# A change to a kernel

A Trainium2 kernel in raw Bass. Each change is traced through the code before it is run; then its result is given, and at the end why.

## The inputs

The reference program's inputs, by name, type and shape:

~~~text
x: float32 [4, 1024, 256]
ctx_768: float32 [4, 64, 192]
L0_xattn_Wq1: float32 [256, 1024]
L0_xattn_Wk1: float32 [256, 1024]
L0_xattn_Wv1: float32 [256, 1024]
L0_xattn_Wo1: float32 [1024, 256]
L0_xattn_bo1: float32 [256]
L0_xattn_Wq2: float32 [256, 1024]
L0_xattn_Wk2: float32 [192, 1024]
L0_xattn_Wv2: float32 [192, 1024]
L0_xattn_Wo2: float32 [1024, 256]
L0_xattn_bo2: float32 [256]
L0_xattn_Wp: float32 [256, 2048]
L0_xattn_bp: float32 [2048]
L0_xattn_W2: float32 [1024, 256]
L0_xattn_b2: float32 [256]
L0_xattn_g1: float32 [256]
L0_xattn_be1: float32 [256]
L0_xattn_g2: float32 [256]
L0_xattn_be2: float32 [256]
L0_xattn_g3: float32 [256]
L0_xattn_be3: float32 [256]
~~~

## The kernel

This version passes the check below. Parts that the changes do not touch are left out, as marked.

~~~python
from collections import namedtuple
from contextlib import ExitStack
import concourse.bass as bass
from concourse import mybir
from concourse.alu_op_type import AluOpType as ALU
F32 = mybir.dt.float32
F32R = mybir.dt.float32r
ACT = mybir.ActivationFunctionType
AX = mybir.AxisListType
PART = 128
BANK = 512
EPS = 1e-5
SEMAPHORES = """
    x_loaded0 x_loaded1 cols_loaded ctx_loaded wkv2_loaded0 wkv2_loaded1 wqk_loaded wv_loaded wq2_loaded wo2_loaded
    wo1_loaded rows_loaded bp_loaded keys2_stored values2_stored keys2_loaded values2_loaded wp_loaded w2_loaded
    xf_loaded0 xf_loaded1 xf_loaded2 xf_loaded3 x1_stored x2_stored y_stored
    const padded wqk_split wv_split ffn_split probs_added bias_added bias3_added scaled2 keys2_lo
    ctx_turned ctx_product wq2_turned keys2_product values2_product ln_turned qk_projected v_projected first_scored
    max_turned scored attended summed out1_product scored2 turned2 out2_product up_product down_product
# ... lines 20 to 26 stand in the diff
    def __init__(self, engine):
        self.engine, self.seen = engine, {}
    def wait_ge(self, semaphore, value):
        if self.seen.get(semaphore.name, 0) < value:
            self.engine.wait_ge(semaphore, value)
            self.seen[semaphore.name] = value
def numbered(keys):
    return {key: i + 1 for i, key in enumerate(keys)}
def block_kernel(nc, x, ctx, Wq1, Wk1, Wv1, Wo1, bo1, Wq2, Wk2, Wv2, Wo2, bo2, Wp, bp, W2, b2,
                 g1, be1, g2, be2, g3, be3, out):
    B, N, DIM = x.shape
    M, CD = ctx.shape[1:]
    INNER = Wq1.shape[1]
    DH = 64
    HEADS = INNER // DH
    HB = HEADS // 2
    SCALE = DH ** -0.5
    FF = W2.shape[0]
    KT = DIM // PART
    PAIRS = HEADS // 2
    TILES = N // PART
    CHUNKS = N // BANK
    TPC = BANK // PART
# ... lines 50 to 52 left out
    GROUPS_B = PAIRS // 4
    GROUPS = B * GROUPS_B
    BC = PAIRS * CHUNKS
    NC = B * BC
# ... lines 57 to 61 left out
    NT = B * TILES
    ROUNDS = NC * TILES
    TERMS = ((0, 0), (0, 1), (1, 0))
    FIRST = ((0, 0),)
    stack = ExitStack()
    with stack:
# ... lines 68 to 78 left out
        rows = sb("rows", [PART, 3, DIM])
        xres = sb("xres", [PART, 2, TILES, DIM])
        hT = sb("hT", [PART, 2, KT, N], F32R)
        xn = sb("xn", [PART, TPC, DIM])
# ... lines 83 to 93 left out
        ones = sb("ones", [PART, DH])
        (oT, pT_first, vT, acc, qk1, sums, inv, qk0, shift, maxima, raw_qk, wqk, raw_v, wv, wo1, pT_more) = overlay(
            ("oT", [PRING, N], F32),
# ... lines 97 to 99 left out
            ("qk1", [4, N], F32R),
            ("sums", [BANK], F32),
            ("inv", [BANK], F32),
            ("qk0", [4, N], F32R),
# ... lines 104 to 108 left out
            ("wv", [2, KT, BANK], F32R),
            ("wo1", [PAIRS, DIM], F32),
            ("pT_more", [PROBS - 4, 2, BANK], F32))
        qk = (qk0, qk1)
        (wkv2, wq2, wq2T, kv2, _, wo2, keys2) = overlay(
            ("wkv2", [2, 2, INNER], F32),
            ("wq2", [KT, INNER], F32),
            ("wq2T", [PAIRS, DIM], F32),
            ("kv2", [2, PAIRS, B * M], F32),
            ("kv2_rest", [8 * BANK], F32),
            ("wo2", [PAIRS, DIM], F32),
            ("keys2", [B, KT, INNER], F32))
        (_, ctx_sb, ctxT) = overlay(
            ("before_ctx", [18 * N], F32),
            ("ctx_sb", [2, CD], F32),
# ... lines 124 to 155 stand in the diff
            ("probs2_kept", [N], F32),
            ("uT1", [2, FT, BANK], F32R),
            ("turned2_kept", [3 * BANK], F32),
            ("gate", [4, BANK], F32),
            ("valuesB_kept", [4, BANK], F32),
            ("u_full", [3, BANK], F32))
        uT = (uT0, uT1)
        xf = xres[:, :, :, :].rearrange("p a (c t) n -> p (a c) t n", t=TPC)
        SC = [ps(f"score{i}", [PART, 2 * BANK]) for i in range(2)]
        FS = ps("first_score", [PART, 2 * BANK])
        PV = ps("attn_out", [PART, BANK])
        PJ = ps("project", [PART, BANK])
        banks = {"S0a": SC[0][:, 0:BANK], "S0b": SC[0][:, BANK:], "S1a": SC[1][:, 0:BANK],
                 "S1b": SC[1][:, BANK:], "T0": FS[:, 0:BANK], "T1": FS[:, BANK:], "PV": PV[:, :], "PJ": PJ[:, :]}
        keys2_dram = nc.dram_tensor("keys2_all", (PART, B, KT * INNER), F32, kind="Internal").ap()
        values2_dram = nc.dram_tensor("values2_all", (PART, B // 2, PAIRS, 2, DIM), F32, kind="Internal").ap()
        x1_dram = nc.dram_tensor("x_middle1", (B - 1, PART, TILES, DIM), F32, kind="Internal").ap()
        x2_dram = nc.dram_tensor("x_middle2", (NCH // 2, PART, TPC, DIM), F32, kind="Internal").ap()
# ... lines 174 to 181 left out
        turn_of = {key: i for i, key in enumerate(TURNS)}
# ... lines 183 to 219 left out
        def first_pass(q):
            C = q // 2 + 1
            return [(C, 8 * (q % 2) + n) for n in range(8)] if C < NC else []
        def slot(q):
# ... lines 224 to 235 left out
            if w % 2 and q // 2 + 1 < NC:
# ... lines 237 to 248 left out
            if p % 4 == 3 and D + 1 < GROUPS:
# ... lines 250 to 252 left out
            return [(*job, f"T{n % 2}") for n, job in enumerate(jobs)] + [(*job, "PJ") for job in last]
        def quarters(q):
            C = q // 2 - 1
# ... lines 256 to 261 left out
        def _(e):
            need = Waits(e)
            free = dict.fromkeys(banks, ((s.const, 0),))
            first_used = [0]
            def bank_free(*names):
                for name in names:
                    for semaphore, value in free[name]:
                        need.wait_ge(semaphore, value)
            def turn_half(key, k, bank):
# ... lines 271 to 277 left out
                free[bank] = ((s.hT_lo, turned_by(key, k)),)
            def turn_norm(key, through=("T0", "T1")):
                for k, bank in enumerate(through):
# ... lines 281 to 284 left out
            def context_turn():
                for a in range(2):
                    for k, rows_k in ((0, PART), (1, CREST)):
                        bank = f"T{k}"
# ... lines 289 to 293 left out
                        free[bank] = ((s.ctx_copied, 2 * a + k + 1),)
            def context_product(n):
# ... lines 296 to 305 left out
                free[bank] = (ctx_there(n),)
            def turn_wq2():
                for k in range(KT):
                    for h in range(PAIRS // 4):
                        bank = f"T{(2 * k + h) % 2}"
# ... lines 311 to 317 left out
                        free[bank] = ((s.wq2T_in, 2 * k + h + 1),)
            def fold_keys(p):
# ... lines 320 to 322 left out
                for k in range(KT):
                    for head, bank in enumerate(fold_banks(p)):
                        r = slice(head * DH, (head + 1) * DH)
# ... lines 326 to 328 left out
                for semaphore, bank in zip((s.keys2_v, s.keys2_a), fold_banks(p)):
                    free[bank] = ((semaphore, p + 1),)
            def fold_values(n):
                half, b2 = divmod(n, B // 2)
                need.wait_ge(s.wo2_loaded, 16)
                bank_free(*fold_banks(n + PAIRS))
                for o in range(2):
                    p = 2 * half + o
                    need.wait_ge(*ctx_there(PAIRS + p))
                    for head, bank in enumerate(fold_banks(n + PAIRS)):
                        r = slice(head * DH, (head + 1) * DH)
                        last = e.matmul(banks[bank][:, o * DIM:(o + 1) * DIM], kv2[r, 1, p, b2 * PART:(b2 + 1) * PART],
                                        wo2[r, p, :], start=True, stop=True)
                last.then_inc(s.values2_product, 1)
                for semaphore, bank in zip((s.values2_v, s.values2_a), fold_banks(n + PAIRS)):
                    free[bank] = ((semaphore, n + 1),)
            def project_qk(P, u, bank="PJ"):
# ... lines 346 to 349 left out
                for i, (w, h) in enumerate(TERMS):
# ... lines 351 to 355 left out
                free[bank] = ((s.split_lo, qk_of[P, u]),)
            def project_v(D, jt, bank="PJ"):
# ... lines 358 to 360 left out
                for i, (h, w) in enumerate(TERMS):
# ... lines 362 to 364 left out
                last.then_inc(s.v_projected, 1)
                free[bank] = ((s.v_copied, TILES * D + jt + 1),)
            def first_score(C, i):
                P, c, t, half, head = C // CHUNKS, C % CHUNKS, i // 4, i // 2 % 2, i % 2
                n = 4 * TPC * C + i
                need.wait_ge(s.split_hi, qk_of[P, 2 + c])
                need.wait_ge(s.split_hi, qk_of[P, half])
                bank_free(f"T{head}")
                need.wait_ge(s.row_max, max(n - 1, 0))
                q0, r = c * BANK + t * PART, slice(head * DH, (head + 1) * DH)
                for m, (w, h) in enumerate(FIRST):
                    last = e.matmul(FS[:, head * BANK:(head + 1) * BANK], qk[P % 2][r, w, q0:q0 + PART],
                                    qk[P % 2][r, 2 + h, half * BANK:(half + 1) * BANK],
                                    start=(m == 0), stop=(m == len(FIRST) - 1))
                last.then_inc(s.first_scored, 1)
# ... lines 380 to 382 left out
            def turn_max(C, bank="PJ"):
# ... lines 384 to 389 left out
                free[bank] = ((s.shift_in, C + 1),)
            def score(R, part, head):
                C, jt = R // TILES, R % TILES
                P, c = C // CHUNKS, C % CHUNKS
                bank, r = SC[R % 2][:, head * BANK:(head + 1) * BANK], slice(head * DH, (head + 1) * DH)
                if part < len(TERMS):
# ... lines 396 to 398 left out
                    if part == 0:
                        bank_free(f"S{R % 2}" + "ab"[head])
                    h, w = TERMS[part]
                    queries, keys = slice(c * BANK, (c + 1) * BANK), slice(jt * PART, (jt + 1) * PART)
                    e.matmul(bank, qk[P % 2][r, 2 + h, keys], qk[P % 2][r, w, queries], start=(part == 0), stop=False)
                else:
                    need.wait_ge(s.shift_in, C + 1)
                    need.wait_ge(s.const, 8)
                    e.matmul(bank, pick[r, :], shift[r, C % 2, :], start=False, stop=True).then_inc(s.scored, 1)
                    free[f"S{R % 2}" + "ab"[head]] = ((s.exponential, R + 1),)
            def attend(R):
# ... lines 410 to 415 left out
                for head in range(2):
                    c0 = p * PART + head * DH
                    last = e.matmul(PV[head * DH:(head + 1) * DH, :], vT[:, v_slot(D, jt), c0:c0 + DH],
                                    p_tile(R)[:, head, :], start=(jt == 0), stop=(jt == TILES - 1))
                last.then_inc(s.attended, 1)
                if jt == TILES - 1:
                    free["PV"] = ((s.oT_written, C + 1),)
            def sum_keys(C, bank="PJ"):
# ... lines 424 to 426 left out
                for head in range(2):
                    last = e.matmul(banks[bank][head * DH:(head + 1) * DH, :], ones[:, :], acc[:, C % 2, head, :],
                                    start=True, stop=True)
                last.then_inc(s.summed, 1)
                free[bank] = ((s.sum_copied, C + 1),)
            def out1(b, t, bank="PJ"):
# ... lines 433 to 435 left out
                for p in range(PAIRS):
                    last = e.matmul(banks[bank][:, 0:DIM], oT[:, (PAIRS * b + p) % PRING, t * PART:(t + 1) * PART],
                                    wo1[:, p, :], start=(p == 0), stop=(p == PAIRS - 1))
                last.then_inc(s.out1_product, 1)
                free[bank] = ((s.x1_added, TILES * b + t + 1),)
# ... lines 441 to 454 left out
            def score2(i):
                j, half_n = i // TILES, i // TPC % 2
                for half in range(2):
                    bank = f"S{i % 2}" + "ab"[half]
                    normed((2, i // TPC))
                    need.wait_ge(s.keys2_hi, KT * (j + 1))
                    if j:
                        need.wait_ge(s.keys2_lo, KT * j)
                    else:
                        need.wait_ge(s.keys2_lo_v, KT)
                    bank_free(bank)
                    for n, (h, w) in enumerate(TERMS):
                        for k in range(KT):
                            last = e.matmul(banks[bank], hT[:, h, k, i % TILES * PART:(i % TILES + 1) * PART],
                                            keys_hl[j % 2][:, w, k, half * BANK:(half + 1) * BANK],
                                            start=(n == k == 0), stop=(n == 2 and k == KT - 1))
                    last.then_inc(s.scored2, 1)
                free[f"S{i % 2}a"] = ((s.exp2_first, i + 1),)
                free[f"S{i % 2}b"] = ((s.soft_sub, i + 1),)
            def turn2(i):
                for half in range(2):
                    bank = f"T{half}"
                    need.wait_ge(s.scaled2, i + 1)
                    bank_free(bank)
                    for j in range(4):
                        p = half * 4 + j
# ... lines 481 to 496 stand in the diff
                i = c * FT + f
                q, o = f * 4 // FT, f % (FT // 4) * PART
                for which, bank in ((1, ("S0a", "S1a")[f % 2]), (0, ("S0b", "S1b")[f % 2])):
                    normed((3, c))
                    need.wait_ge(s.ffn_split, 4 * (q + 1))
                    bank_free(bank)
                    for term, (w, h) in enumerate(TERMS):
                        for k in range(KT):
                            last = e.matmul(banks[bank], wp[q][:, w, k, which, o:o + PART],
                                            hT[:, h, k, (c % 2) * BANK:(c % 2 + 1) * BANK],
                                            start=(term == k == 0), stop=(term == 2 and k == KT - 1))
                    last.then_inc(s.up_product, 1)
                    free[bank] = ((s.gelu if which else s.gated, i + 1),)
            def ffn_down(c, j):
                bank = ("PV", "PJ")[j % 2]
                need.wait_ge(s.u_hi, FT * (c + 1))
# ... lines 513 to 515 left out
                for i, (o, h) in enumerate(TERMS):
                    for f in range(FT):
                        last = e.matmul(banks[bank][:, 0:DIM], uT[c % 2][:, o, f, j * PART:(j + 1) * PART],
                                        w2[:, h, f, :], start=(i == f == 0), stop=(i == 2 and f == FT - 1))
                last.then_inc(s.down_product, 1)
                free[bank] = ((s.y_added, TPC * c + j + 1),)
# ... lines 522 to 538 left out
            for q in range(SPELLS):
                passes, parts = first_pass(q), [0, 0]
                for n in range(20):
                    for head in range(2):
                        if n not in PASSES[head]:
                            score(4 * q + parts[head] // 4, parts[head] % 4, head)
                            parts[head] += 1
# ... lines 546 to 550 left out
                if q and q % 2 == 0:
                    pass_free()
                    sum_keys(q // 2 - 1, "T1")
# ... lines 554 to 559 left out
            for i in range(NT + 3):
# ... lines 561 to 572 left out
                if i == 0:
                    sum_keys(NC - 1, "T0")
# ... lines 575 to 585 left out
        def _(e):
# ... lines 587 to 602 left out
            def ln_rows(key, root, src, mv, rs, slots=range(TPC)):
                need.wait_ge(s.ln_rstd, root)
                need.wait_ge(s.ln_turned, KT * turn_of[key])
                for j in slots:
                    e.tensor_scalar(xn[:, j, :], src(j), mv[:, j, 0:1], rs[:, j:j + 1],
                                    ALU.subtract, ALU.mult).then_inc(s.ln_rows, 1)
# ... lines 609 to 620 left out
            def turn_half(key, k, bank):
                hi, lo = (hT[:, w, k, key[1] % 2 * BANK:(key[1] % 2 + 1) * BANK] for w in range(2))
# ... lines 623 to 631 left out
                e.tensor_tensor(lo, banks[bank], hi.bitcast(F32), ALU.subtract).then_inc(s.hT_lo, 1)
            def turn_norm(key, through=("T0", "T1")):
                for k, bank in enumerate(through):
                    turn_half(key, k, bank)
            def context_turn():
                bpt = PART // M
                for a in range(2):
                    for k, rows_k in ((0, PART), (1, CREST)):
                        need.wait_ge(s.ctx_turned, 2 * a + k + 1)
                        e.tensor_copy(ctxT[0:rows_k, k, a * bpt:(a + 1) * bpt, :],
                                      banks[f"T{k}"][0:rows_k, 0:PART].rearrange("p (b m) -> p b m", b=bpt)
# ... lines 643 to 648 left out
            def fold_keys(p):
                need.wait_ge(s.keys2_product, p + 1)
                need.wait_ge(s.ctx_product, 2 * PAIRS)
                e.tensor_scalar(keys2[:, :, :, p * PART:p * PART + DH],
                                banks[fold_banks(p)[0]].rearrange("p (k b m) -> p b k m", k=KT, b=B), SCALE, None, ALU.mult
                                ).then_inc(s.keys2_v, 1)
            def fold_values(n):
                half, b2 = divmod(n, B // 2)
                need.wait_ge(s.values2_product, n + 1)
                need.wait_ge(s.keys2_product, PAIRS)
                e.tensor_copy(values2[:, b2, 2 * half:2 * half + 2, 0, :],
                              banks[fold_banks(n + PAIRS)[0]].rearrange("p (o n) -> p o n", o=2)).then_inc(s.values2_v, 1)
            def split_qk(P, u, bank="PJ"):
# ... lines 662 to 664 left out
                hi, lo = (qk[P % 2][:, 2 * kind + w, span] for w in range(2))
                e.scalar_tensor_tensor(lo, banks[bank], SCALE if kind == 0 else 1.0, hi.bitcast(F32),
                                       ALU.mult, ALU.subtract).then_inc(s.split_lo, 1)
            def row_max(C, i):
                t, half, head = i // 4, i // 2 % 2, i % 2
                need.wait_ge(s.first_scored, 4 * TPC * C + i + 1)
                need.wait_ge(s.max_in, max(TPC * C + t - 1, 0))
                e.tensor_reduce(nmax[:, t % 2, half, head:head + 1], FS[:, head * BANK:(head + 1) * BANK], AX.X, ALU.max,
# ... lines 673 to 679 left out
            def invert_sums(C, quarter):
                part = slice(quarter * BANK // 4, (quarter + 1) * BANK // 4)
                need.wait_ge(s.sum_copied, C + 1)
                need.wait_ge(s.oT_scaled, C)
                e.reciprocal(inv[:, part], sums[:, part]).then_inc(s.sum_inverse, 1)
            def out1(b, t, bank="PJ"):
                need.wait_ge(s.out1_product, TILES * b + t + 1)
                need.wait_ge(s.bias_added, bias_of[1, TILES * b + t])
                e.tensor_tensor(xres[:, b % 2, t, :], banks[bank][:, 0:DIM], xres[:, b % 2, t, :], ALU.add
# ... lines 689 to 699 left out
            def split_keys(k, half):
                hi, lo = (keys_hl[0][:, w, k, half * BANK:(half + 1) * BANK] for w in range(2))
                need.wait_ge(s.keys2_hi, k + 1)
                last = e.tensor_tensor(lo, lo.bitcast(F32), hi.bitcast(F32), ALU.subtract)
                if half:
                    last.then_inc(s.keys2_lo_v, 1)
            def soften2(i):
                P3 = probs[i % 3][:, :].rearrange("p (h m) -> p h m", h=HEADS)
                need.wait_ge(s.exp2, i + 1)
                e.tensor_reduce(lsum2[:, i % 2, HB:], P3[:, HB:], AX.X, ALU.add).then_inc(s.soft_sum, 1)
                need.wait_ge(s.soft_sum, i + 1)
                need.wait_ge(s.scaled2, max(i - 1, 0))
                e.reciprocal(rsum2[:, i % 2, :], lsum2[:, i % 2, :]).then_inc(s.soft_inverse, 1)
            def exponential2(i):
                s3 = SC[i % 2][:, :].rearrange("p (h m) -> p h m", h=HEADS)
                P3 = probs[i % 3][:, :].rearrange("p (h m) -> p h m", h=HEADS)
                nm = nmax2[:, i % 2, :]
                need.wait_ge(s.scored2, 2 * i + 2)
                if i >= 2:
                    need.wait_ge(s.exp2, i - 1)
                    need.wait_ge(s.soft_sub, i - 1)
                e.tensor_reduce(nm, s3, AX.X, ALU.max, negate=True).then_inc(s.soft_max, 1)
                if i % TPC in (2, 3) and CHUNKS <= i // TPC + 1 < NCH:
                    turn_half((2, i // TPC + 1), i % TPC - 2, ("PJ", "PV")[i % 2])
                need.wait_ge(s.soft_max, i + 1)
                need.wait_ge(s.turned2, 2 * (i - 2) if i >= 3 else 0)
                need.wait_ge(s.max_turned, NC)
                if i == 2:
                    need.wait_ge(s.oT_scaled, NC)
# ... lines 729 to 738 stand in the diff
                rows_of = xf[:, i // TPC % 4, i % TPC, :]
                e.tensor_tensor(rows_of, banks[("PJ", "PV")[i % 2]][:, 0:DIM], rows_of, ALU.add
                                ).then_inc(s.x2_added, 1)
                need.wait_ge(s.x2_added, i + 1)
                ln_stats(rows_of, mv3[:, i, :], (3, i))
            def ffn_up(c, f):
                i = c * FT + f
                need.wait_ge(s.up_product, 2 * i + 2)
                need.wait_ge(s.gelu, i + 1)
                need.wait_ge(s.u_hi, i - 2 if i >= 3 else 0)
                need.wait_ge(s.u_lo, i - 2 if i >= 3 else 0)
                e.scalar_tensor_tensor(u_full[:, i % 3, :], banks[("S0b", "S1b")[f % 2]], bp_col[:, f:f + 1],
                                       gate[:, i % 4, :], ALU.add, ALU.mult).then_inc(s.gated, 1)
                need.wait_ge(s.u_hi, i + 1)
                need.wait_ge(s.gated, i + 1)
                need.wait_ge(s.down_product, TPC * (c - 1) if c >= 2 else 0)
                e.tensor_tensor(uT[c % 2][:, 1, f, :], u_full[:, i % 3, :], uT[c % 2][:, 0, f, :].bitcast(F32),
                                ALU.subtract).then_inc(s.u_lo, 1)
            def ffn_down(c, j):
                need.wait_ge(s.down_product, TPC * c + j + 1)
                need.wait_ge(s.bias3_added, c + 1)
                e.tensor_tensor(xf[:, c % 4, j, :], banks[("PV", "PJ")[j % 2]][:, 0:DIM], xf[:, c % 4, j, :],
# ... lines 761 to 806 left out
            for i in range(NT + 3):
# ... lines 808 to 819 left out
                if i == 1:
                    for quarter in range(4):
                        invert_sums(NC - 1, quarter)
# ... lines 823 to 844 left out
        def _(e):
# ... lines 846 to 870 left out
            def hT_free(key):
                norm, i = key
                if norm == 1 and i >= CHUNKS:
                    b = i // CHUNKS
                    need.wait_ge(s.qk_projected, qk_of[PAIRS * b - 1, 2 + i % CHUNKS])
                    need.wait_ge(s.v_projected, GROUPS_B * TILES * b)
                elif norm == 2 and i < CHUNKS:
                    need.wait_ge(s.qk_projected, qk_of[PAIRS * B - 1, 2 + i])
                    need.wait_ge(s.v_projected, GROUPS * TILES)
# ... lines 880 to 896 left out
            def turn_norm(key, through=("T0", "T1")):
                for k, bank in enumerate(through):
                    turn_half(key, k, bank)
            def context_product(n):
                if n % 2:
                    need.wait_ge(s.ctx_product, n + 1)
                    e.copy(kv2[:, n // PAIRS, n % PAIRS, :], banks[CTX_BANKS[n % 6]][:, 0:B * M]).then_inc(s.kv2_a, 1)
            def turn_wq2():
                for k in range(KT):
                    for h in range(PAIRS // 4):
                        need.wait_ge(s.wq2_turned, 2 * k + h + 1)
                        e.copy(wq2T[:, 4 * h:4 * h + 4, k * PART:(k + 1) * PART],
                               banks[f"T{(2 * k + h) % 2}"].rearrange("p (j n) -> p j n", j=4)).then_inc(s.wq2T_in, 1)
            def fold_keys(p):
                need.wait_ge(s.keys2_product, p + 1)
                need.wait_ge(s.ctx_product, 2 * PAIRS)
                e.activation(keys2[:, :, :, p * PART + DH:(p + 1) * PART],
                             banks[fold_banks(p)[1]].rearrange("p (k b m) -> p b k m", k=KT, b=B), ACT.Copy, scale=SCALE
                             ).then_inc(s.keys2_a, 1)
            def fold_values(n):
                half, b2 = divmod(n, B // 2)
                need.wait_ge(s.values2_product, n + 1)
                need.wait_ge(s.keys2_product, PAIRS)
                e.copy(values2[:, b2, 2 * half:2 * half + 2, 1, :],
                       banks[fold_banks(n + PAIRS)[1]].rearrange("p (o n) -> p o n", o=2)).then_inc(s.values2_a, 1)
            def split_qk(P, u, bank="PJ"):
                kind, c = (1 if u < 2 else 0), u % 2
                need.wait_ge(s.qk_projected, qk_of[P, u])
                if P >= 2:
                    need.wait_ge(s.scored, 4 * TILES * (P - 1))
# ... lines 927 to 930 left out
            def copy_v(D, jt, bank="PJ"):
                n = TILES * D + jt
                need.wait_ge(s.v_projected, n + 1)
# ... lines 934 to 936 left out
                if n >= VRING:
                    D0, jt0 = divmod(n - VRING, TILES)
                    need.wait_ge(s.attended, (4 * CHUNKS * (D0 + 1) - 1) * TILES + jt0 + 1)
                e.copy(vT[:, v_slot(D, jt), :], banks[bank]).then_inc(s.v_copied, 1)
            def copy_shift(C, bank="PJ"):
                need.wait_ge(s.max_turned, C + 1)
                need.wait_ge(s.scored, max(2 * TILES * (C - 1), 0))
                e.copy(shift[:, C % 2, :], banks[bank]).then_inc(s.shift_in, 1)
            def exponential(R):
                need.wait_ge(s.scored, 2 * R + 2)
                need.wait_ge(s.values2_product, PAIRS // 2 * (B // 2))
                if R >= PROBS:
                    before = R - PROBS
                    need.wait_ge(s.attended, before + 1)
# ... lines 951 to 953 left out
            def write_oT(C):
                P, c = C // CHUNKS, C % CHUNKS
                need.wait_ge(s.attended, TILES * (C + 1))
                need.wait_ge(s.values2_stored, 16)
                if P >= PRING:
                    b = (P - PRING) // PAIRS
                    need.wait_ge(s.out1_product, TILES * b + TPC * (c + 1))
                e.copy(oT[:, P % PRING, c * BANK:(c + 1) * BANK], PV[:, :]).then_inc(s.oT_written, 1)
            def copy_sums(C, bank="PJ"):
                need.wait_ge(s.summed, C + 1)
                need.wait_ge(s.sum_inverse, 4 * C)
                e.copy(sums[:, :], banks[bank]).then_inc(s.sum_copied, 1)
            def whole_array(jobs):
                for job in jobs:
                    if job[0] == "qk":
                        split_qk(*job[1:])
                    elif job[0] == "v":
                        copy_v(*job[1:])
                    elif job[0] == "max":
                        copy_shift(*job[1:])
                    elif job[0] == "ln":
                        turn_half(*job[1:])
            def split_keys(j, k):
# ... lines 977 to 982 stand in the diff
                nm, ls = nmax2[:, i % 2, :], lsum2[:, i % 2, :]
                need.wait_ge(s.soft_max, i + 1)
                need.wait_ge(s.turned2, 2 * (i - 2) if i >= 3 else 0)
                need.wait_ge(s.scored, 2 * ROUNDS)
                need.wait_ge(s.max_turned, NC)
                if i == 2:
                    need.wait_ge(s.oT_scaled, NC)
                need.wait_ge(s.soft_inverse, max(i - 1, 0))
                for h in range(HB):
                    last = e.activation(P3[:, h], s3[:, h], ACT.Exp, bias=nm[:, h:h + 1], accum_out=ls[:, h:h + 1])
                last.then_inc(s.exp2_first, 1)
# ... lines 994 to 1002 stand in the diff
                need.wait_ge(s.bp_loaded, 16)
                need.wait_ge(s.out2_product, NT - TILES)
                need.wait_ge(s.gated, i - 3 if i >= 4 else 0)
                e.activation(gate[:, i % 4, :], banks[("S0a", "S1a")[f % 2]], ACT.Gelu,
# ... lines 1007 to 1014 stand in the diff
            ln_root(mv1[:, :, 1], (1, 0), (1, TILES - 1))
            turn_wq2()
            for c in range(CHUNKS):
                turn_norm((1, c))
                for p in range(PAIRS // 2):
                    fold_keys(PAIRS // 2 * c + p)
            for u, bank in zip((0, 2, 1, 3), CTX_BANKS):
                split_qk(0, u, bank)
            for n in range(PAIRS // 2 * (B // 2)):
                fold_values(n)
            for i in range(2 * TPC):
                copy_v(0, i, ("S0a", "S0b", "S1a", "S1b")[i % 4])
            copy_shift(0)
            for q in range(SPELLS):
# ... lines 1029 to 1038 left out
                if q in (SPELLS - 3, SPELLS - 2):
                    split_keys(0, q - SPELLS + 3)
                exponential(4 * q + 2)
                exponential(4 * q + 3)
                if q and q % 2 == 0:
                    write_oT(q // 2 - 1)
                    copy_sums(q // 2 - 1, "T1")
                whole_array(slot(q))
            write_oT(NC - 1)
            for i in range(NT + 3):
                if 0 <= i - 2 < NT:
                    turn2(i - 2)
                if i % TPC in (2, 3) and CHUNKS <= i // TPC + 1 < NCH:
                    turn_half((2, i // TPC + 1), i % TPC - 2, ("PJ", "PV")[i % 2])
                if i < NT:
# ... lines 1054 to 1059 stand in the diff
                if i % TILES in (3, 4) and i // TILES + 1 < B:
                    split_keys(i // TILES + 1, i % TILES - 3)
                if i == NT - 4:
                    ln_root(mv3[:, 0:NT - TILES, 1], (3, 0), (3, NT - TILES - 1))
                if i == NT:
                    turn_norm((3, 0), ("S0a", "S0b"))
            ln_root(mv3[:, NT - TILES:, 1], (3, 1), (3, NT - 1))
            for c in range(NCH + 1):
                for f in range(FT):
                    if c < NCH:
                        ffn_up(c, f)
                    if f == 5 and c + 1 < NCH:
                        turn_norm((3, c + 1))
        @block.gpsimd
        def _(e):
            need = Waits(e)
            def split_weights(raw, hi, lo, semaphore, n):
                e.tensor_scalar(hi, raw, 1.0, 1.0, ALU.mult, ALU.mult).then_inc(semaphore, 1)
                need.wait_ge(semaphore, 2 * n + 1)
                e.tensor_tensor(lo, raw, hi.bitcast(F32), ALU.subtract).then_inc(semaphore, 1)
# ... lines 1080 to 1085 left out
            def split_wv(D):
                flat = "p k n -> p (k n)"
                need.wait_ge(s.wv_loaded, 16 * (D + 1))
                need.wait_ge(s.v_projected, TILES * D)
# ... lines 1090 to 1103 left out
            def add_bias3(i):
                need.wait_ge(*rows_there((3, i)))
                need.wait_ge(s.rows_loaded, 48)
                e.tensor_tensor(xf[:, i % 4], xf[:, i % 4], rows[:, 2:3, :].to_broadcast([PART, TPC, DIM]), ALU.add
                                ).then_inc(s.bias3_added, 1)
            def add_probs(R):
# ... lines 1110 to 1112 left out
                if jt == 1:
                    need.wait_ge(s.keys2_stored, 16)
                    need.wait_ge(s.summed, max(C - 1, 0))
                    e.tensor_tensor(total, p_tile(R - 1), p_tile(R), ALU.add).then_inc(s.probs_added, 1)
                else:
                    need.wait_ge(s.probs_added, (TILES - 1) * C + jt - 1)
                    e.tensor_tensor(total, total, p_tile(R), ALU.add).then_inc(s.probs_added, 1)
            def scale_oT(C):
                there = oT[:, C // CHUNKS % PRING, C % CHUNKS * BANK:(C % CHUNKS + 1) * BANK]
                need.wait_ge(s.sum_inverse, 4 * (C + 1))
                need.wait_ge(s.oT_written, C + 1)
                e.tensor_tensor(there, there, inv[:, :], ALU.mult).then_inc(s.oT_scaled, 1)
            def scale2(i):
                P3 = probs[i % 3][:, :].rearrange("p (h m) -> p h m", h=HEADS)
                need.wait_ge(s.soft_inverse, i + 1)
                e.tensor_tensor(P3, P3, rsum2[:, i % 2, :].unsqueeze(2).to_broadcast([PART, HEADS, M]), ALU.mult
                                ).then_inc(s.scaled2, 1)
            def split_keys(j, k, half):
                hi, lo = (keys_hl[j % 2][:, w, k, half * BANK:(half + 1) * BANK] for w in range(2))
                need.wait_ge(s.keys2_hi, KT * j + k + 1)
# ... lines 1133 to 1138 stand in the diff
                need.wait_ge(s.w2_loaded, 16)
                if n % 2:
                    part = slice(q * f4, (q + 1) * f4)
                    split_weights(w2_in[:, 1, part], w2[:, 0, part], w2[:, 1, part], s.ffn_split, n)
                else:
                    split_weights(wp_in[q][:, 1], wp[q][:, 0], wp[q][:, 1], s.ffn_split, n)
            e.memset(ident[:, :], 0.0).then_inc(s.const, 1)
            need.wait_ge(s.const, 1)
            e.affine_select(out=ident[:, :], in_=ident[:, :], compare_op=ALU.not_equal, fill=1.0, base=0,
                            pattern=[[-1, PART]], channel_multiplier=1).then_inc(s.const, 1)
            e.memset(eps[:, :], EPS).then_inc(s.const, 1)
            e.memset(maxima[:, :, :, :], 0.0).then_inc(s.const, 1)
            e.memset(ones[:, :], 1.0).then_inc(s.const, 1)
            e.memset(pick[:, :].bitcast(F32), 0.0).then_inc(s.const, 1)
            need.wait_ge(s.const, 6)
            for r in (0, DH):
# ... lines 1155 to 1161 left out
            for q in range(SPELLS):
                P, b, qb = q // 4, q // QB, q % QB
                if q >= 4 and q % 2 == 0:
                    scale_oT(q // 2 - 2)
                if q == SPELLS - 1:
                    scale_oT(NC - 2)
                for R in range(4 * q, 4 * q + 4):
                    if R % TILES:
                        add_probs(R)
                if q % 16 == 2 and q // 16 + 1 < GROUPS:
                    split_wv(q // 16 + 1)
                if q % 4 == 1 and P + 2 < B * PAIRS:
                    split_wqk(P + 2)
                if b + 1 < B and qb in (QB - 6, QB - 3):
                    add_bias1(CHUNKS * (b + 1) + (qb == QB - 3))
            add_bias2(0, range(TPC))
            for i in range(NT + 3):
                if i == 2:
# ... lines 1180 to 1185 stand in the diff
                    add_bias2(i // TPC + 1, (2 * (i % TPC) - 4, 2 * (i % TPC) - 3))
                if i % TILES in (4, 5) and i // TILES + 1 < B:
                    split_keys(i // TILES + 1, i % TILES - 4, 0)
                    split_keys(i // TILES + 1, i % TILES - 4, 1)
                if i >= TILES + 4 and i % 2 == 0 and i // 2 - TILES // 2 - 2 < 8:
                    split_ffn(i // 2 - TILES // 2 - 2)
            for c in range(NCH):
                add_bias3(c)
        @block.sync
        def _(e):
            need = Waits(e)
            def load_x(b):
                e.dma_start(xres[:, b % 2], x[b].rearrange("(t p) d -> p t d", p=PART)).then_inc(x_loaded[b % 2], 16)
            def load_wqk(P):
                need.wait_ge(s.wqk_split, 2 * P)
                for i, w in enumerate((Wq1, Wk1)):
                    e.dma_start(raw_qk[:, i], w.rearrange("(k p) n -> p k n", p=PART)[:, :, weights_of(P)]
                                ).then_inc(s.wqk_loaded, 16)
            def load_wv(D):
                c = D % GROUPS_B * BANK
                need.wait_ge(s.wv_split, 2 * D)
                e.dma_start(raw_v[:, :, :], Wv1.rearrange("(k p) n -> p k n", p=PART)[:, :, c:c + BANK]
                            ).then_inc(s.wv_loaded, 16)
            def load_keys2(j):
                need.wait_ge(s.keys2_stored, 16)
                e.dma_start(keys_hl[j % 2][:, 1].bitcast(F32).rearrange("p k n -> p (k n)"),
                            keys2_dram[:, ORDER[j]]).then_inc(s.keys2_loaded, 16)
# ... lines 1213 to 1220 stand in the diff
                need.wait_ge(s.x1_stored, 16 * (B - 1))
                e.dma_start(xf[:, i % 4], x1_dram[b, :, i % CHUNKS * TPC:(i % CHUNKS + 1) * TPC, :]
                            ).then_inc(xf_loaded[i % 4], 16)
            e.dma_start(ctx_sb[:, :, :], ctx.rearrange("b m c -> (b m) c").rearrange("(a p) c -> p a c", p=PART)
                        ).then_inc(s.ctx_loaded, 16)
            for i, w in enumerate((Wk2, Wv2)):
                e.dma_start(wkv2[:, i, 0], w[0:PART]).then_inc(wkv2_loaded[i], 16)
                e.dma_start(wkv2[0:CREST, i, 1], w[PART:CD]).then_inc(wkv2_loaded[i], 16)
                if i == 0:
                    load_x(0)
            e.dma_start(wq2[:, :, :], Wq2.rearrange("(k p) n -> p k n", p=PART)).then_inc(s.wq2_loaded, 16)
            load_wqk(0)
            for i, v in enumerate((g1, be1, g2, be2, g3, be3)):
                e.dma_start(cols[:, i, :], v.rearrange("(k p) -> p k", p=PART),
                            allow_slow_non_contiguous=True).then_inc(s.cols_loaded, 16)
            e.dma_start(wo2[:, :, :], Wo2.rearrange("(q p) n -> p q n", p=PART)).then_inc(s.wo2_loaded, 16)
            load_wv(0)
            for i, v in enumerate((bo1, bo2, b2)):
                e.dma_start(rows[:, i, :], v.rearrange("(a n) -> a n", a=1).to_broadcast([PART, DIM])
# ... lines 1240 to 1249 left out
            e.dma_start(values2_dram, values2[:, :, :, :, :]).then_inc(s.values2_stored, 16)
            load_x(1)
            for P in range(B * PAIRS):
                if P % 4 == 0 and P // 4 + 1 < GROUPS:
                    load_wv(P // 4 + 1)
                if P + 2 < B * PAIRS:
                    load_wqk(P + 2)
                b = P // PAIRS
                if P % PAIRS == 1 and b:
                    need.wait_ge(s.x1_added, TILES * b)
                    e.dma_start(x1_dram[b - 1], xres[:, (b - 1) % 2]).then_inc(s.x1_stored, 16)
                    need.wait_ge(s.x1_stored, 16 * b)
                    need.wait_ge(s.ln_agg, stat_of[2, TILES * b - 1])
                    if b + 1 < B:
                        load_x(b + 1)
# ... lines 1265 to 1279 stand in the diff
                    e.dma_start(wp_in[q][:, 1, :, which],
                                Wp.rearrange("(k p) n -> p k n", p=PART)[:, :, c:c + QF // 2]).then_inc(s.wp_loaded, 16)
            e.dma_start(w2_in[:, 1], W2.rearrange("(f p) n -> p f n", p=PART)).then_inc(s.w2_loaded, 16)
            for i in range(NCH // 2):
                need.wait_ge(s.x2_added, TPC * (i + 1))
                e.dma_start(x2_dram[i], xf[:, i % 4]).then_inc(s.x2_stored, 16)
                if i % CHUNKS == 1 and i // CHUNKS + 2 < B:
                    j = i // CHUNKS + 2
                    need.wait_ge(s.scored2, 2 * TILES * (j - 1))
                    load_keys2(j)
                    need.wait_ge(s.out2_product, TILES * (j - 1))
                    load_values2(j)
                need.wait_ge(s.x2_stored, 16 * (i + 1))
                need.wait_ge(s.ln_agg, stat_of[3, TPC * (i + 1) - 1])
                load_x1(i + NCH // 2)
# ... lines 1295 to 1325 left out
~~~

## The check

Each version is built for the chip and then run in the instruction-level simulator with its race detector on. The run must end, and the outputs must be finite and agree with the reference within bounds. A version can fail by a data race, a semaphore race, a deadlock, NaN or inf, wrong values, a read of memory that it has not written, or a refusal by the build. The simulator fills memory that was never written with NaN and refuses most reads of bytes that still belong to an earlier tile.

## Change 1, to the kernel above

~~~diff
--- before.py
+++ after.py
@@ -20,7 +20,7 @@
     ctx_copied kv2_v keys2_v values2_v ln_stats ln_agg ln_rstd ln_rows ln_negated hT_full_v hT_lo split_lo row_max max_in
     sum_inverse oT_scaled x1_added x2_added soft_max soft_sub soft_sum soft_inverse p2T_v gated u_lo y_added
     ln_root ln_centred ln_rows_a hT_hi hT_full kv2_a wq2T_in keys2_a values2_a split_hi v_copied shift_in exponential oT_written sum_copied
-    keys2_hi keys2_lo_v exp2_first exp2 p2T_a gelu u_hi
+    keys2_hi keys2_lo_v exp2_first exp2 p2T_a gelu u_hi values2_hi values2_lo
 """
 Semaphores = namedtuple("Semaphores", SEMAPHORES.split())
 class Waits:
@@ -124,32 +124,36 @@
             ("ctxT", [2, B, M], F32))
         (values2,) = overlay(("values2", [B // 2, PAIRS, 2, DIM], F32))
         QF = 2 * FF // 4
-        (wp0, wp1, wp2, wp3, _, crossB, w2, _, probs2, crossA, probs0, probs1, turned0, turned1, nmax2, lsum2, rsum2,
+        (wp0, wp1, wp2, wp3, _, crossB, w2, turned_lo0, turned_lo1, turned_lo2, _, valuesA_lo, valuesB_lo, probs2, crossA, probs0, probs1, turned0, turned1, nmax2, lsum2, rsum2,
          _, turned2, valuesA, valuesB, _) = overlay(
             *((f"wp{q}", [2, KT, 2, QF // 2], F32R) for q in range(4)),
             ("oT_rest", [N], F32),
             ("crossB", [2, KT, INNER], F32R),
             ("w2", [2, FT, DIM], F32R),
-            ("uT0_kept", [8 * N], F32),
+            *((f"turned_lo{n}", [PAIRS, PART], F32R) for n in range(3)),
+            ("acc_kept", [N], F32),
+            ("valuesA_lo", [PAIRS, DIM], F32R),
+            ("valuesB_lo", [PAIRS, DIM], F32R),
             ("probs2", [N], F32),
             ("crossA", [2, KT, INNER], F32R),
             ("probs0", [N], F32),
             ("probs1", [N], F32),
-            ("turned_0", [PAIRS, PART], F32),
-            ("turned_1", [PAIRS, PART], F32),
+            ("turned_0", [PAIRS, PART], F32R),
+            ("turned_1", [PAIRS, PART], F32R),
             *((name, [2, HEADS], F32) for name in ("nmax2", "lsum2", "rsum2")),
             ("wqk_rest", [BANK - 6 * HEADS], F32),
-            ("turned_2", [PAIRS, PART], F32),
-            ("valuesA", [PAIRS, DIM], F32),
-            ("valuesB", [PAIRS, DIM], F32),
+            ("turned_2", [PAIRS, PART], F32R),
+            ("valuesA", [PAIRS, DIM], F32R),
+            ("valuesB", [PAIRS, DIM], F32R),
             ("u_kept", [3, BANK], F32))
         wp = (wp0, wp1, wp2, wp3)
         (wp0_in, wp1_in, wp2_in, wp3_in, _, w2_in) = overlay(
             *((f"wp{q}_in", [2, KT, 2, QF // 2], F32) for q in range(4)), ("before_w2", [5 * N], F32),
             ("w2_in", [2, FT, DIM], F32))
         wp_in = (wp0_in, wp1_in, wp2_in, wp3_in)
-        keys_hl, values, probs, turned = (crossA, crossB), (valuesA, valuesB), (probs0, probs1, probs2), (
-            turned0, turned1, turned2)
+        keys_hl, probs = (crossA, crossB), (probs0, probs1, probs2)
+        values = ((valuesA, valuesA_lo), (valuesB, valuesB_lo))
+        turned = ((turned0, turned_lo0), (turned1, turned_lo1), (turned2, turned_lo2))
         (_, uT0, _, uT1, _, gate, _, u_full) = overlay(
             ("weights_kept", [17 * N], F32),
             ("uT0", [2, FT, BANK], F32R),
@@ -481,16 +485,20 @@
                         last = e.transpose(banks[bank][:, j * PART:(j + 1) * PART],
                                            probs[i % 3][:, p * PART:(p + 1) * PART], ident[:, :])
                     last.then_inc(s.turned2, 1)
-                    free[bank] = ((s.p2T_v if half else s.p2T_a, i + 1),)
+                    free[bank] = ((s.p2T_v, 2 * i + half + 1),)
             def out2(i):
                 bank, j = ("PJ", "PV")[i % 2], i // TILES
-                need.wait_ge(s.p2T_a, i + 1)
-                need.wait_ge(s.p2T_v, i + 1)
-                need.wait_ge(s.values2_loaded, 32 * (j + 1))
+                need.wait_ge(s.p2T_a, 2 * i + 2)
+                need.wait_ge(s.values2_hi, 2 * (j + 1))
                 bank_free(bank)
-                for p in range(PAIRS):
-                    last = e.matmul(banks[bank][:, 0:DIM], turned[i % 3][:, p, :], values[j % 2][:, p, :],
-                                    start=(p == 0), stop=(p == PAIRS - 1))
+                for n, (w, v) in enumerate(TERMS):
+                    if w:
+                        need.wait_ge(s.p2T_v, 2 * i + 2)
+                    if v:
+                        need.wait_ge(s.values2_lo, 2 * (j + 1))
+                    for p in range(PAIRS):
+                        last = e.matmul(banks[bank][:, 0:DIM], turned[i % 3][w][:, p, :], values[j % 2][v][:, p, :],
+                                        start=(n == p == 0), stop=(n == 2 and p == PAIRS - 1))
                 last.then_inc(s.out2_product, 1)
                 free[bank] = ((s.x2_added, i + 1),)
             def ffn_up(c, f):
@@ -729,10 +737,13 @@
                 e.tensor_tensor(P3[:, HB:], s3[:, HB:], nm[:, HB:].unsqueeze(2).to_broadcast([PART, HB, M]), ALU.add
                                 ).then_inc(s.soft_sub, 1)
             def turn2(i):
-                need.wait_ge(s.turned2, 2 * i + 2)
+                need.wait_ge(s.attended, ROUNDS)
+                need.wait_ge(s.summed, NC)
                 need.wait_ge(s.out2_product, max(i - 2, 0))
-                e.tensor_copy(turned[i % 3][:, 4:8, :].rearrange("p j n -> p (j n)"), banks["T1"]
-                              ).then_inc(s.p2T_v, 1)
+                for half in range(2):
+                    hi, lo = (part[:, 4 * half:4 * half + 4, :].rearrange("p j n -> p (j n)") for part in turned[i % 3])
+                    need.wait_ge(s.p2T_a, 2 * i + half + 1)
+                    e.tensor_tensor(lo, banks[f"T{half}"], hi.bitcast(F32), ALU.subtract).then_inc(s.p2T_v, 1)
             def out2(i):
                 need.wait_ge(s.out2_product, i + 1)
                 need.wait_ge(s.bias_added, bias_of[2, i])
@@ -977,6 +988,12 @@
                 hi, lo = (keys_hl[j % 2][:, w, k, :] for w in range(2))
                 need.wait_ge(s.keys2_loaded, 16 * (j + 1))
                 e.copy(hi, lo.bitcast(F32)).then_inc(s.keys2_hi, 1)
+            def split_values(j, half):
+                hi, lo = (part[:, 4 * half:4 * half + 4, :] for part in values[j % 2])
+                need.wait_ge(s.values2_loaded, 32 * (j + 1))
+                if j == 1:
+                    need.wait_ge(s.out1_product, NT)
+                e.copy(hi, lo.bitcast(F32)).then_inc(s.values2_hi, 1)
             def exponential2(i):
                 s3 = SC[i % 2][:, :].rearrange("p (h m) -> p h m", h=HEADS)
                 P3 = probs[i % 3][:, :].rearrange("p (h m) -> p h m", h=HEADS)
@@ -994,9 +1011,11 @@
                 need.wait_ge(s.soft_sub, i + 1)
                 e.activation(probs[i % 3][:, BANK:], probs[i % 3][:, BANK:], ACT.Exp).then_inc(s.exp2, 1)
             def turn2(i):
-                need.wait_ge(s.turned2, 2 * i + 1)
                 need.wait_ge(s.out2_product, max(i - 2, 0))
-                e.copy(turned[i % 3][:, 0:4, :].rearrange("p j n -> p (j n)"), banks["T0"]).then_inc(s.p2T_a, 1)
+                for half in range(2):
+                    need.wait_ge(s.turned2, 2 * i + half + 1)
+                    e.copy(turned[i % 3][0][:, 4 * half:4 * half + 4, :].rearrange("p j n -> p (j n)"),
+                           banks[f"T{half}"]).then_inc(s.p2T_a, 1)
             def ffn_up(c, f):
                 i = c * FT + f
                 need.wait_ge(s.up_product, 2 * i + 1)
@@ -1007,8 +1026,7 @@
                              bias=bp_col[:, FT + f:FT + f + 1]).then_inc(s.gelu, 1)
                 need.wait_ge(s.gated, i + 1)
                 need.wait_ge(s.down_product, TPC * (c - 1) if c >= 2 else 0)
-                if c == 1:
-                    need.wait_ge(s.out2_product, NT)
+                need.wait_ge(s.out2_product, NT)
                 e.copy(uT[c % 2][:, 0, f, :], u_full[:, i % 3, :]).then_inc(s.u_hi, 1)
             for n in range(2 * PAIRS):
                 context_product(n)
@@ -1054,6 +1072,8 @@
                     exponential2(i)
                 if i == 0:
                     copy_sums(NC - 1, "T0")
+                if i < NT and i % TILES in (0, 1):
+                    split_values(i // TILES, i % TILES)
                 if i in (TPC, 2 * TPC):
                     ln_root(mv2[:, NT - TILES + i - TPC:NT - TILES + i, 1], (2, B - 2 + i // TPC),
                             (2, NT - TILES + i - 1))
@@ -1133,6 +1153,10 @@
                 last = e.tensor_tensor(lo, lo.bitcast(F32), hi.bitcast(F32), ALU.subtract)
                 if half:
                     last.then_inc(s.keys2_lo, 1)
+            def split_values(j, half):
+                hi, lo = (part[:, 4 * half:4 * half + 4, :] for part in values[j % 2])
+                need.wait_ge(s.values2_hi, 2 * j + half + 1)
+                e.tensor_tensor(lo, lo.bitcast(F32), hi.bitcast(F32), ALU.subtract).then_inc(s.values2_lo, 1)
             def split_ffn(n):
                 q, f4 = n // 2, FT // 4
                 need.wait_ge(s.wp_loaded, 16 * 8)
@@ -1180,6 +1204,8 @@
                     scale_oT(NC - 1)
                 if 0 <= i - 1 < NT:
                     scale2(i - 1)
+                if i < NT and i % TILES in (1, 2):
+                    split_values(i // TILES, i % TILES - 1)
                 if i == 2:
                     add_bias2(1, range(TPC))
                 if i % TPC in (2, 3) and CHUNKS <= i // TPC + 1 < NCH:
@@ -1213,8 +1239,9 @@
             def load_values2(j):
                 b2, half = divmod(ORDER[j], 2)
                 need.wait_ge(s.values2_stored, 16)
+                need.wait_ge(s.values2_hi, 2 * j)
                 for head in range(2):
-                    e.dma_start(values[j % 2][head * DH:(head + 1) * DH, :, :],
+                    e.dma_start(values[j % 2][1][head * DH:(head + 1) * DH, :, :].bitcast(F32),
                                 values2_dram[half * M:(half + 1) * M, b2, :, head, :]).then_inc(s.values2_loaded, 16)
             def load_x1(i):
                 b = ORDER[i // CHUNKS]
@@ -1265,15 +1292,16 @@
                     else:
                         load_x1(0)
                         load_x1(1)
-            need.wait_ge(s.v_projected, GROUPS * TILES)
-            load_values2(0)
             need.wait_ge(s.scored, 2 * ROUNDS - 4 * TILES)
             load_keys2(0)
+            need.wait_ge(s.scored, 2 * ROUNDS)
+            need.wait_ge(s.first_scored, 4 * TPC * NC)
+            load_values2(0)
             need.wait_ge(s.attended, ROUNDS)
             need.wait_ge(s.probs_added, (TILES - 1) * NC)
             load_keys2(1)
+            load_values2(1)
             need.wait_ge(s.out1_product, NT)
-            load_values2(1)
             for q in range(4):
                 for which in range(2):
                     c = which * FF + q * QF // 2
~~~

### Trace

1. The diff, hunk by hunk.
- Semaphores `values2_hi` and `values2_lo` are added.
- The overlay cuts `uT0_kept` [8*N] into `turned_lo0..2`, `acc_kept`, `valuesA_lo` and `valuesB_lo`. `turned_*` and `values*` become F32R, and `values` and `turned` become (hi, lo) pairs.
- PE `turn2` frees both T banks on `p2T_v`. `out2` runs three terms with new waits.
- DVE `turn2` writes both lo halves, and ACT `turn2` writes both hi halves.
- ACT gains `split_values`, and its `ffn_up` always waits `out2_product` NT.
- Pool gains `split_values`.
- Sync loads into lo with a `values2_hi` wait, and the first two loads move.

2. Sizes. `KT*B*M` fills one bank in `fold_keys`, and two context groups of 128 rows give B*M=256. So KT=2, DIM=256, and M=64 gives B=4. `probs` [N] viewed as (h m) with HEADS=16 gives N=1024. Then PAIRS=8, TILES=8, CHUNKS=2, NT=32, NC=64, ROUNDS=512. The new block is 3*1024 + 1024 + 2*2048 = 8192 words, exactly the 8*N it replaces. Nothing after it moves.

3. Offsets in units of N. The wp tiles take 0-8, `oT_rest` 8-9, `crossB` 9-13, `w2` 13-17, `turned_lo` 17-20, `acc_kept` 20-21, `valuesA_lo` 21-23, `valuesB_lo` 23-25, `probs2` 25-26, `crossA` 26-30, `probs0` and `probs1` 30-32, turned0 and turned1 32-34, turned2 34.5-35.5, `valuesA` 35.5-37.5, `valuesB` 37.5-39.5. `("weights_kept", [17 * N], F32)` puts uT0 at 17-25, which agrees.

4. Old tenants. Some overlay lines are left out, so positions are derived from the printed order and shapes. With `qk0` (4N) under crossA at 26-30, `sums` and `inv` are 25-26, `qk1` is 21-25, `acc` (2*2*512 words) is 19-21, and `vT` ends at 19. The wait `scored` 2*ROUNDS-4*TILES before `load_keys2(0)` fits qk0, since only P=31 remains, and that one uses qk1.

5. Can the DMA into `valuesA_lo` meet a live qk1? Sync now waits `s.scored, 2 * ROUNDS` = 1024 and `s.first_scored, 4 * TPC * NC` = 1024. Each of 512 rounds increments `scored` once per head. `first_score` reaches n=16*63+15, so its 1024th increment is the last. Both PE readers of qk1 are finished. `load_values2(1)` into 23-25 is later on the same queue, under the same waits.

6. Can DVE writes to `turned_lo` meet vT or acc? DVE `turn2` waits `s.attended, ROUNDS`, which ends the vT reads, and `s.summed, NC`, which ends the PE reads of acc. Pool's acc writes precede those reads through `sum_keys`. The last `sum_keys(NC - 1, "T0")` is issued on PE at i=0, so the wait is reachable.

7. ACT now writes words that DVE wrote before: `turned[1][4:8]` at 33.5-34 over the wqk area, and the other upper halves. ACT's own `split_qk` waited each `qk_projected`, `copy_v` each `v_projected`, and `exponential2` waits `scored` and `max_turned` in full. The old weight and maxima readers are therefore done. `valuesA` hi over the wv area is covered by the final `v_projected`. `valuesB` hi over wo1 has `if j == 1: need.wait_ge(s.out1_product, NT)`.

8. turn2 by hand. For i=0, PE transposes into T0 and T1, with `turned2` 1 and 2. ACT waits 1, copies T0, `p2T_a`=1; then waits 2, copies T1, `p2T_a`=2. DVE waits 1, subtracts T0, `p2T_v`=1; then waits 2, subtracts T1, `p2T_v`=2. Do ACT and DVE collide in a bank? DVE enters a bank only after ACT's copy from it has completed; ACT in T1 beside DVE in T0 is two banks, which the Trainium skill's PSUM page allows. PE frees T0 at 2i+1 and T1 at 2i+2, matching DVE, whose finish implies ACT's.

9. Slot reuse at i=3: ACT and DVE both wait `out2_product` 1, so out2(0) has read turned[0] hi and lo. DVE's own read of the old hi came before `p2T_v` 2, for which out2(0) waited. At i=31 the wait is 29, meaning out2(28), and 28%3 = 31%3 = 1. That closes it.

10. out2 group. `start` is true only at n=0, p=0, `stop` only at n=2, p=7. Pairs run hi·hi, hi·lo, lo·hi. The lo values wait comes with v=1 and `p2T_v` with w=1. All operands are F32R, last written before the matmuls by ACT, DVE or Pool with F32R output; the PSUM inputs go to ACT and DVE only, and Pool touches SBUF alone.

11. values for j=0. Sync's `values2_hi` wait is 0. Two DMAs bring `values2_loaded` to 32. ACT at i=0 and i=1 copies the halves (`values2_hi` 1, 2). Pool at i=1 and i=2 subtracts in place (`values2_lo` 1, 2). Is two DMAs on one semaphore ambiguous? The wait is for the full 32, and load 1 waits `values2_hi` 2, hence load 0 has landed in full. The DMA page's warning about shared semaphores is met.

12. Deadlock around load 1: sync waits `values2_hi` 2, reached at ACT i=1. That needs score2(1) and keys already loaded, and nothing behind this point on sync. The wp loads come later, while Pool's `split_ffn` first runs at i=12. ACT i=8 waits `values2_loaded` 64 and `out1_product` 32; ACT's `ln_root` for the last rows is called in that same iteration, just after. The out1 call sites are left out.

13. Load 2: sync at i=1 has `x2_added` 8, then `out2_product` 8 and `values2_hi` 4 (ACT i=9). It overwrites `valuesA_lo`, whose readers out2(0..7) are done. ACT i=16 waits 96, which carries that order to the hi write. Load 3: `out2_product` 16 and `values2_hi` 6 (ACT i=17), needed at ACT i=24. Neither load needs the ACT trip that awaits it.

14. FFN overlap. uT0 hi (17-21) and lo (21-25) now lie on live cross-attention data. ACT's unconditional `out2_product` NT guards hi, and DVE's lo follows `u_hi`. `gate` over `valuesA` keeps NT-TILES=24, after the last use at j=2. Could the earlier NT wait lock PE? ACT reaches it after its NT+3 loop, with `turn2(31)` already issued. PE's FFN call order is left out.

15. Weighing. No printed line gives a race, a stale read or a cycle. The riskiest new access is the DMA into `valuesA_lo` over qk1, closed by `need.wait_ge(s.first_scored, 4 * TPC * NC)` together with the full `scored` wait. The split operands keep nearly full precision. Remaining doubt lies in left-out overlay lines and call orders. The forecast is a pass.

Verdict before the run: it passes the check (chance of passing: 84 in 100).

### Result

The version passed the check.

## Why change 1 passed

A near version failed with a semaphore race:

~~~text
SemaphoreRace: Activation (I-22305) waits for semaphore $116 values2_loaded >= 32, which can be met by SP (I-25350) (incremented it to 16), SP (I-25351) (incremented it to 32) and also by SP (I-25355) (incremented it to 48), SP (I-25356) (incremented it to 64): on hardware the wait may pass after either.
~~~

From that version to this one:

~~~diff
--- before.py
+++ after.py
@@ -1240,4 +1240,5 @@
                 b2, half = divmod(ORDER[j], 2)
                 need.wait_ge(s.values2_stored, 16)
+                need.wait_ge(s.values2_hi, 2 * j)
                 for head in range(2):
                     e.dma_start(values[j % 2][1][head * DH:(head + 1) * DH, :, :].bitcast(F32),
~~~

The weak point is `values2_loaded`, one count for every values load. The change places `load_values2(0)` and `load_values2(1)` on the sync queue with only `attended`, `probs_added` and `load_keys2(1)` between them. Those waits say nothing about load 0 having landed. Each load is two DMAs of 16, so ACT's wait for 32 in `split_values(0, 0)` could be met by a mixture of the four. The near version failed so: its message names ACT waiting for 32 and four SP increments, to 16, 32, 48 and 64.

The kept line is `need.wait_ge(s.values2_hi, 2 * j)`. For j=1 it holds sync until ACT has made both copies of j=0; both follow the wait for 32, so no later DMA can add to that count. The same line gives 4 before load 2 and 6 before load 3.

In the kernel before the change, PE was the waiter and load 1 stood behind `need.wait_ge(s.out1_product, NT)`. That was likely its protection, but PE's call order is left out.

The rule comes from the message and from the Trainium skill's DMA page: two DMAs in flight on one semaphore can fill a wait before the first has landed. A chip run is not run here.

The trace in hindsight. Step 11 decided it: "load 1 waits `values2_hi` 2, hence load 0 has landed in full", which is the very line the near version lacks. Step 12 rightly found that this wait makes no cycle, because ACT reaches 2 at i=1. Recounted: 8192 words, 1024 for `first_scored`, the `values2_hi` waits 2, 4 and 6, and `out2_product` 29 at i=31 all agree. Steps 4 to 7 placed the old tenants partly on left-out overlay lines, and steps 12 and 14 left the call sites of `out1` and PE's FFN order open. The pass settles these for the simulator alone.

To carry over. When loads that share one counting semaphore are moved closer together, or their waiter moves to another engine, check that each later load waits for something that follows the earlier load's full-count wait, or follows all the increments which that wait counts.
